# Transformer block with adaptive norm, latent attention and routed expert layer

A Trainium2 kernel in raw Bass, and a series of changes to it. Each change is traced through the code, then its result is given.

The kernel runs as a series of blocks in which the five engines each follow their own instruction stream. One block loops over 32 batch-head pairs for attention: the tensor engine fills PSUM, the scalar engine takes exponentials, the scalar, vector and GpSimd engines split the probabilities into fp16 parts, and `raw` and `rinv` carry a head's result to `o_n`. The next block projects `o_n`, adds it to `x1`, normalises, routes tokens and scatters rows to `xbuf`; the expert block then runs eight experts through double-buffered weights, and the last block gathers, gates and stores. Explicit semaphores order the engines, with counts that rise across all loop passes and are mostly written through `after`, `upto` and `past`. Some semaphores are raised by `sem_inc` before a loop, so that the first waits can pass.

## The inputs

The reference program's inputs, by name, type and shape:

~~~text
L0_attn_h_t: float32 [4, 1024, 256]
L0_attn_W_DQ: float32 [256, 32]
L0_attn_b_DQ: float32 [32]
L0_attn_W_UQ: float32 [32, 1024]
L0_attn_b_UQ: float32 [1024]
L0_attn_W_DKV: float32 [256, 32]
L0_attn_b_DKV: float32 [32]
L0_attn_W_UK: float32 [32, 1024]
L0_attn_b_UK: float32 [1024]
L0_attn_W_UV: float32 [32, 1024]
L0_attn_b_UV: float32 [1024]
L0_attn_W_QR: float32 [32, 256]
L0_attn_b_QR: float32 [256]
L0_attn_W_KR: float32 [256, 32]
L0_attn_b_KR: float32 [32]
L0_attn_W_O: float32 [1024, 256]
L0_attn_b_O: float32 [256]
L0_ffn_router_w: float32 [8, 256]
L0_ffn_w1: float32 [8, 256, 1024]
L0_ffn_b1: float32 [8, 1024]
L0_ffn_w2: float32 [8, 1024, 256]
L0_ffn_b2: float32 [8, 256]
L0_c: float32 [4, 256]
L0_wmod: float32 [256, 1536]
~~~

## The kernel

This version passes the check below. Parts that the changes do not touch are left out, as marked.

~~~python
from contextlib import ExitStack
import numpy as np
import concourse.bass as bass
from concourse import mybir
fp32 = mybir.dt.float32
fp16 = mybir.dt.float16
i32 = mybir.dt.int32
u32 = mybir.dt.uint32
ALU = mybir.AluOpType
ACT = mybir.ActivationFunctionType
AX = mybir.AxisListType
P = 128
B, S, D = 4, 1024, 256
H, DK, DC, DR = 8, 128, 32, 32
E, F = 8, 1024
N = B * S
CAP = -(-3 * N // (2 * E))
KD = D // P
ST = S // P
NT = N // P
SLOTS = E * CAP
ET = CAP // P
FT = F // P
HALF = 512
LR = DC + DR
QROWS = 3 * DC + 2
SCALE = float(DK + DR) ** -0.5
EPS = 1e-5
ALL = tuple(range(8))
CAST_ACT = (0, 3, 6)
CAST_POOL = (1, 2, 4, 5, 7)
SUB_POOL = (1, 3, 5, 7)
SUB_DVE = (0, 2, 4, 6)
def count_after(events, head, k):
    return (head + 1) * len(events) + events.index(k) + 1
def adaln_block(nc, h_t, W_DQ, b_DQ, W_UQ, b_UQ, W_DKV, b_DKV, W_UK, b_UK, W_UV, b_UV, W_QR, b_QR,
# ... lines 37 to 39 left out
    xbuf = nc.dram_tensor("xbuf", [SLOTS + P, D], fp32).ap()
    ybuf = nc.dram_tensor("ybuf", [SLOTS, D], fp32).ap()
    ctx = ExitStack()
    with ctx:
        def sem(name):
            return ctx.enter_context(nc.semaphore(name))
        def sb(scope, name, shape, dt=fp32):
            return scope.enter_context(nc.sbuf_tensor(name, shape, dt))
        def ps(scope, name, shape, dt=fp32):
            return scope.enter_context(nc.psum_tensor(name, shape, dt))
# ... lines 50 to 54 left out
        GA, SB_, CB, GB = range(4)
# ... lines 56 to 64 left out
        x1 = sb(ctx, "x1", [P, NT, D])
        slot_of = sb(ctx, "slot_of", [P, NT], u32)
        gate_of = sb(ctx, "gate_of", [P, NT])
        loads = sem("loads")
        zeroed = sem("zeroed")
        const_v = sem("const_v")
        def wait_apart(eng, *waits):
            waits = [(sm, value if isinstance(value, int) else eng.compute_val(value)) for sm, value in waits]
            eng.wait_ge(const_v, 1)
            for sm, value in waits:
                eng.wait_ge(sm, value)
        inner = ExitStack()
        KA = sb(inner, "KA", [P, N], fp16)
        KB = sb(inner, "KB", [LR + 2, N], fp16)
        CQ = sb(inner, "CQ", [QROWS, N], fp16)
        VV = sb(inner, "VV", [P, NT, P], fp16)
        GQ = sb(inner, "GQ", [QROWS, H, P], fp16)
# ... lines 82 to 105 left out
        G = sb(one, "G", [QROWS, H, P])
# ... lines 107 to 133 left out
        ALL_LOADS = 16 * (2 + 4 + 8 + 12 + 4 + 3)
        with nc.Block() as block:
            @block.sync
            def _(sp):
                for b in range(B):
                    sp.dma_start(xs[:, b * ST:(b + 1) * ST, :],
                                 x_tiles[:, b * ST:(b + 1) * ST, :]).then_inc(x_in, 16)
                sp.dma_start(wm[:], wmod.rearrange("(k p) n -> p k n", p=P)).then_inc(loads, 16)
                sp.dma_start(wo[:], W_O.rearrange("(h d) n -> d h n", d=DK)).then_inc(loads, 16)
                sp.wait_ge(const_v, 1)
                for n in range((SLOTS + P) // (7 * P)):
                    sp.dma_start(xbuf[n * 7 * P:(n + 1) * 7 * P, :].rearrange("(p r) d -> p (r d)", p=P),
                                 zeros[:]).then_inc(zeroed, 16)
                sp.wait_ge(zeroed, 16 * ((SLOTS + P) // (7 * P)))
            @block.scalar
            def _(ac):
                def load(dst, src):
                    ac.dma_start(dst, src).then_inc(loads, 16)
# ... lines 152 to 193 left out
            def _(pool):
                nc.gpsimd.memset(ident[:], 0.0).then_inc(const_p, 1)
                nc.gpsimd.memset(ident16[:], 0.0).then_inc(const_p, 1)
                nc.gpsimd.memset(upto16[:], 1.0).then_inc(const_p, 1)
                pool.wait_ge(const_p, 3)
                for m in (ident, ident16):
                    nc.gpsimd.affine_select(out=m[:], in_=m[:], compare_op=ALU.not_equal, fill=1.0, base=0,
                                            pattern=[[-1, P]], channel_multiplier=1).then_inc(const_p, 1)
                nc.gpsimd.affine_select(out=upto16[:], in_=upto16[:], compare_op=ALU.is_ge, fill=0.0, base=0,
                                        pattern=[[1, P]], channel_multiplier=-1).then_inc(const_p, 1)
                nc.gpsimd.iota(iota_i[:, 0:E], pattern=[[-1, E]], base=E, channel_multiplier=0).then_inc(const_p, 1)
                nc.gpsimd.iota(iota_i[:, E:2 * E], pattern=[[CAP, E]], base=0, channel_multiplier=0).then_inc(const_p, 1)
                nc.gpsimd.iota(iota_i[:, 2 * E:2 * E + 1], pattern=[[0, 1]], base=SLOTS, channel_multiplier=1).then_inc(const_p, 1)
                fills = ((ones16[:], 1.0), (onesrow[:], 1.0), (mz[:], 0.0), (raw[:], 1.0), (VV[:, :, 2 * DC:P], 1.0),
                         (KB[LR:LR + 2, :], -1.0), (CQ[3 * DC:QROWS, :], 1.0))
                for n, (dst, value) in enumerate(fills):
                    pool.wait_ge(const_p, 9 + n)
                    nc.gpsimd.memset(dst, value).then_inc(const_p, 1)
                for b in range(B):
                    pool.wait_ge(const_p, 16)
                    pool.wait_ge(const_v, 2)
                    pool.wait_ge(ln_var, b + 1)
                    nc.gpsimd.tensor_tensor(rstd[:], vare[:], minus_half[:], ALU.pow).then_inc(ln_rstd, 1)
# ... lines 217 to 385 left out
        o_n = latents.enter_context(nc.sbuf_tensor("o_n", [P, H // 2, N], fp32, side="right"))
        QA = sb(two, "QA", [P, 4, S], fp16)
        QB = sb(two, "QB", [LR + 2, 4, S], fp16)
# ... lines 389 to 414 left out
        HALVES = (0, 1)
        SIXTEEN = tuple(range(16))
        STEPS = (0, 1, 2)
        ONCE = (0,)
        def cast_of(k):
            return (cast_a, CAST_ACT) if k in CAST_ACT else (cast_p, CAST_POOL)
        def sub_of(k):
            return (sub_d, SUB_DVE) if k in SUB_DVE else (sub_p, SUB_POOL)
        def after(t, u, pair, k):
            events = pair[1]
            return 4 * len(events) * t + ((u + 1) * len(events) + events.index(k) + 1)
# ... lines 426 to 432 left out
        def ahead(u, k, n):
            return u + (k + n) // 8, (k + n) % 8
        def slots(body, t, head_range, k_range=ALL):
            for u in head_range:
                for k in k_range:
                    body(t, u, k)
        with nc.Block() as block:
            @block.tensor
            def _(te):
# ... lines 442 to 481 left out
                def values(t, u, k):
# ... lines 483 to 487 left out
                    for part, slots_of in ((prob_hi, 4), (prob_lo, 2)):
                        for f in HALVES:
                            last = mm(acc_ps[:, f * HALF:(f + 1) * HALF],
                                      VV[:, bass.ds(b * ST + k, 1), :].rearrange("p a c -> p (a c)"),
                                      part[:, k % slots_of, f * HALF:(f + 1) * HALF],
                                      start=k == 0 and part is prob_hi, stop=k == 7 and part is prob_lo)
                    last.then_inc(pv_done, 1)
                def look_ahead(t, u, k):
                    if k < 4:
# ... lines 497 to 502 left out
                def slot(t, u, k):
                    scores(t, *ahead(u, k, 2))
                    look_ahead(t, u, k)
                    values(t, u, k)
# ... lines 507 to 518 left out
            def _(ac):
                def exponentials(t, j, k):
                    ac.wait_ge(scores_ready, after(t, j, (0, ALL), k))
                    pj, pk = ahead(j, k, -4)
                    ac.wait_ge(sub_of(pk)[0], after(t, pj, sub_of(pk), pk))
                    nc.scalar.activation(prob[:, k % 4, :], st_ps[k % 2][:], ACT.Exp).then_inc(exp_done, 1)
                def query_high(t, j):
                    for f in HALVES:
                        ac.wait_ge(q_ready, after(t, j, (0, HALVES), f))
                        nc.scalar.activation(QA[:, j % 4, f * HALF:(f + 1) * HALF], x_ps[f][:], ACT.Copy).then_inc(qa_done, 1)
                def max_rows_out(t, j):
                    for f in HALVES:
                        ac.wait_ge(mrow_ready, after(t, j, (0, HALVES), f))
                        nc.scalar.activation(QB[LR:LR + 2, j % 4, f * HALF:(f + 1) * HALF], x_ps[f][LR:LR + 2, :],
                                             ACT.Copy).then_inc(mrow_done, 1)
                def round_probs(t, j, k):
                    pj, pk = ahead(j, k, -4)
                    ac.wait_ge(exp_done, after(t, j, (0, ALL), k))
                    ac.wait_ge(pv_done, after(t, pj, (0, ALL), pk))
                    nc.scalar.activation(prob_hi[:, k % 4, :], prob[:, k % 4, :], ACT.Copy).then_inc(cast_a, 1)
                def ahead_part(t, u, k):
                    if k == 4:
                        query_high(t, u + 2)
                        max_rows_out(t, u + 1)
                    if k >= 6 or u >= 0:
                        exponentials(t, *ahead(u, k, 2))
                    j, kk = ahead(u, k, 1)
                    if (k == 7 or u >= 0) and kk in CAST_ACT:
                        round_probs(t, j, kk)
                def slot(t, u, k):
                    ahead_part(t, u, k)
                    if k == 0:
                        ac.wait_ge(raw_done, after(t, u - 1, (0, ONCE), 0))
                        ac.wait_ge(norm_done, after(t, u - 2, (0, ONCE), 0))
                        nc.scalar.activation(rinv[:], raw[LR:P, :], ACT.Ln).then_inc(rinv_done, 1)
                        ac.wait_ge(rinv_done, after(t, u - 1, (0, HALVES), 0))
                        nc.scalar.activation(rinv[:], rinv[:], ACT.Exp, scale=-1.0).then_inc(rinv_done, 1)
                    if k == 7:
                        ac.wait_ge(pv_done, after(t, u, (0, ALL), 7))
                        ac.wait_ge(norm_done, after(t, u - 1, (0, ONCE), 0))
                        nc.scalar.activation(raw[:], acc_ps[:], ACT.Copy).then_inc(raw_done, 1)
                for sm, n in ((exp_done, 8), (cast_a, len(CAST_ACT)), (qa_done, 2), (mrow_done, 2), (raw_done, 1)):
                    ac.sem_inc(sm, n)
                query_high(0, 0)
                slots(ahead_part, 0, (-1,))
                with ac.Fori(0, B * H // 4) as t:
                    slots(slot, t, range(4))
                ac.wait_ge(raw_done, B * H + 1)
                nc.scalar.activation(rinv[:], raw[LR:P, :], ACT.Ln).then_inc(rinv_done, 1)
                ac.wait_ge(rinv_done, 2 * B * H + 1)
                nc.scalar.activation(rinv[:], rinv[:], ACT.Exp, scale=-1.0).then_inc(rinv_done, 1)
            @block.gpsimd
            def _(pool):
                def part(t, j, k):
                    pj, pk = ahead(j, k, -4)
                    if k in CAST_POOL:
                        wait_apart(pool, (exp_done, after(t, j, (0, ALL), k)), (pv_done, after(t, pj, (0, ALL), pk)))
                        nc.gpsimd.tensor_scalar(prob_hi[:, k % 4, :], prob[:, k % 4, :], 1.0, 1.0,
                                                ALU.mult, ALU.mult).then_inc(cast_p, 1)
                    if k in SUB_POOL:
                        pj, pk = ahead(j, k, -2)
                        pool.wait_ge(pv_done, after(t, pj, (0, ALL), pk))
                        pool.wait_ge(cast_of(k)[0], after(t, j, cast_of(k), k))
                        nc.gpsimd.tensor_tensor(prob_lo[:, k % 2, :], prob[:, k % 4, :], prob_hi[:, k % 4, :],
                                                ALU.subtract).then_inc(sub_p, 1)
                pool.sem_inc(cast_p, len(CAST_POOL))
                pool.sem_inc(sub_p, len(SUB_POOL))
                part(0, 0, 0)
                with pool.Fori(0, B * H // 4) as t:
                    slots(lambda t, u, k: part(t, *ahead(u, k, 1)), t, range(4))
            @block.vector
            def _(v):
# ... lines 591 to 596 left out
                def maxima(t, j, q):
                    for f in HALVES:
                        v.wait_ge(smax_ready, after(t, j, (0, SIXTEEN), 2 * q + f))
                        nc.vector.tensor_reduce(part_max[:, q, f:f + 1], x_ps[f][:], AX.X, ALU.max).then_inc(smax_done, 1)
# ... lines 601 to 608 left out
                def low_probs(t, j, k):
                    pj, pk = ahead(j, k, -2)
                    v.wait_ge(pv_done, after(t, pj, (0, ALL), pk))
                    v.wait_ge(cast_of(k)[0], after(t, j, cast_of(k), k))
                    nc.vector.tensor_tensor(prob_lo[:, k % 2, :], prob[:, k % 4, :], prob_hi[:, k % 4, :],
                                            ALU.subtract).then_inc(sub_d, 1)
                def normalise(t, u):
# ... lines 616 to 618 left out
                    nc.vector.tensor_tensor(o_n[r:r + LR, bass.ds(h >> 1, 1), bass.ds(b * S, S)].rearrange("p a n -> p (a n)"),
                                            raw[0:LR, :], rinv[:], ALU.mult).then_inc(norm_done, 1)
                def ahead_part(t, u, k):
                    if k < 4:
                        maxima(t, u + 1, k + 4)
                    if k == 3:
                        split_maxima(t, u + 1)
                    if k == 4:
                        query_low(t, u + 2)
                    if k >= 4:
                        maxima(t, u + 2, k - 4)
                    j, kk = ahead(u, k, 1)
                    if (k == 7 or u >= 0) and kk in SUB_DVE:
                        low_probs(t, j, kk)
                def slot(t, u, k):
                    ahead_part(t, u, k)
                    if k == 1:
                        normalise(t, u - 1)
# ... lines 637 to 645 left out
                nc.vector.tensor_tensor(o_n[LR:P, H // 2 - 1, (B - 1) * S:N], raw[0:LR, :], rinv[:],
                                        ALU.mult).then_inc(norm_done, 1)
        inner.close()
        three = ExitStack()
# ... lines 650 to 696 left out
        NROUTE = 27
        KR = tuple(range(NROUTE))
        def upto(t, u, n, k):
            return 2 * n * t + (u * n + k + 1)
        with nc.Block() as block:
            @block.scalar
            def _(ac):
                with ac.Fori(0, B // 2) as t:
                    for u in range(2):
                        for n in range(2 * ST):
                            if n < ST:
                                if n >= 2 or u:
                                    ac.wait_ge(projected, upto(t, u, ST, n - 2))
                                else:
                                    ac.wait_ge(projected, 2 * ST * t)
                                nc.scalar.activation(stage[:, n % 2, :, :], o_n[:, :, bass.ds((2 * t + u) * S + n * P, P)],
                                                     ACT.Copy).then_inc(staged, 1)
                            else:
                                m = n - ST
                                ac.wait_ge(turned, upto(t, u, ST, m))
                                nc.scalar.activation(hsT[:, m % 2, :, :], tr_ps[m % 2][:], ACT.Copy).then_inc(turned_out, 1)
                        ac.wait_ge(route, upto(t, u, NROUTE, 1))
                        nc.scalar.activation(ex[:], below[:], ACT.Exp).then_inc(exps3, 1)
            @block.gpsimd
            def _(pool):
                for b in range(B):
                    if b:
                        pool.wait_ge(biased, b)
                    nc.gpsimd.tensor_tensor(gbias[:], attn_bias[:], mod[:, b, GA, :], ALU.mult).then_inc(gbias_done, 1)
                    pool.wait_ge(gbias_done, b + 1)
                    nc.gpsimd.tensor_tensor(x1[:, b * ST:(b + 1) * ST, :], x1[:, b * ST:(b + 1) * ST, :],
                                            gbias[:].unsqueeze(1).broadcast_to([P, ST, D]), ALU.add).then_inc(biased, 1)
                with pool.Fori(0, B // 2) as t:
                    for u in range(2):
                        for g in range(2):
                            pool.wait_ge(var3_done, upto(t, u, 2, g))
                            nc.gpsimd.tensor_tensor(rstd3[:, 4 * g:4 * g + 4], var3[:, 4 * g:4 * g + 4],
                                                    minus_half[:, 0:4], ALU.pow).then_inc(rstd3_done, 1)
                            for n in range(4 * g, 4 * g + 4):
                                wait_apart(pool, (centred, upto(t, u, ST, n)))
                                nc.gpsimd.tensor_tensor(hs[:, u, n, :], hs[:, u, n, :],
                                                        mod[:, bass.ds(2 * t + u, 1), CB, :].rearrange("p a d -> p (a d)"),
                                                        ALU.mult).then_inc(modulated, 1)
                                wait_apart(pool, (modulated, upto(t, u, 2 * ST, 2 * n)))
                                nc.gpsimd.tensor_tensor(hs[:, u, n, :], hs[:, u, n, :],
                                                        mod[:, bass.ds(2 * t + u, 1), SB_, :].rearrange("p a d -> p (a d)"),
                                                        ALU.add).then_inc(modulated, 1)
                        pool.wait_ge(zeroed, 16 * ((SLOTS + P) // (7 * P)))
                        pool.wait_ge(route, upto(t, u, NROUTE, NROUTE - 1))
                        wait_apart(pool, (modulated, upto(t, u, 2 * ST, 2 * ST - 1)))
                        for n in range(ST):
                            nc.gpsimd.indirect_dma_start(
                                out=xbuf, out_offset=bass.IndirectOffsetOnAxis(ap=to_slot[:, u, n:n + 1], axis=0),
                                in_=hs[:, u, n, :], in_offset=None).then_inc(scattered[u], 16)
                for u in range(2):
                    pool.wait_ge(scattered[u], 16 * ST * B // 2)
            @block.vector
            def _(v):
                def centre(v, t, u, g):
                    v.wait_ge(rstd3_done, upto(t, u, 2, g))
                    for n in range(4 * g, 4 * g + 4):
                        nc.vector.tensor_scalar(hs[:, u, n, :],
                                                x1[:, bass.ds((2 * t + u) * ST + n, 1), :].rearrange("p a d -> p (a d)"),
                                                mv3[:, n, 0:1], rstd3[:, n:n + 1], ALU.subtract, ALU.mult).then_inc(centred, 1)
                def routing(v, t, u):
                    made = [0]
                    def step(ins, wait=True):
                        ins.then_inc(route, 1)
                        v.wait_ge(route, upto(t, u, NROUTE, made[0]))
                        made[0] += 1
                    def wide(ap):
                        return ap.unsqueeze(2).broadcast_to([P, ST, E])
                    rev_w = rev[:].unsqueeze(1).broadcast_to([P, ST, E])
                    first_w = first_slot[:].unsqueeze(1).broadcast_to([P, ST, E])
                    at = bass.ds((2 * t + u) * ST, ST)
                    V = nc.vector
                    v.wait_ge(logits, upto(t, u, ST, ST - 1))
                    step(V.tensor_reduce(top[:], lg_ps[:], AX.X, ALU.max))
                    v.wait_ge(exps3, 2 * t + u)
                    step(V.tensor_tensor(below[:], lg_ps[:], wide(top[:]), ALU.subtract))
                    step(V.scalar_tensor_tensor(ranked[:], below[:], 0.0, rev_w, ALU.is_equal, ALU.mult))
                    step(V.tensor_reduce(best[:], ranked[:], AX.X, ALU.max))
                    v.wait_ge(pos_ready, 2 * t + u)
                    step(V.tensor_tensor(onehot[:], rev_w, wide(best[:]), ALU.is_equal))
                    step(V.tensor_copy(cum[:, 0, :], cum[:, ST, :]))
                    for n in range(ST):
                        step(V.tensor_tensor(cum[:, n + 1, :], cum[:, n, :], onehot[:, n, :], ALU.add))
                    v.wait_ge(pos_ready, 2 * t + u + 1)
                    step(V.tensor_tensor(picked[:], pos_ps[:], onehot[:], ALU.mult))
                    step(V.tensor_reduce(pos[:], picked[:], AX.X, ALU.add))
                    step(V.tensor_tensor(ranked[:], first_w, onehot[:], ALU.mult))
                    step(V.tensor_reduce(start_of[:], ranked[:], AX.X, ALU.add))
                    step(V.tensor_scalar(kept[:], pos[:], float(CAP), None, ALU.is_le))
                    step(V.tensor_scalar(moved[:], pos[:], float(CAP), -1.0, ALU.min, ALU.add))
                    step(V.tensor_tensor(slot_f[:], moved[:], start_of[:], ALU.add))
                    step(V.tensor_copy(slot_of[:, at], slot_f[:]))
                    step(V.scalar_tensor_tensor(moved[:], slot_f[:], trash[:], kept[:], ALU.subtract, ALU.mult))
                    v.wait_ge(scattered[u], 16 * ST * t)
                    step(V.tensor_scalar(to_slot[:, u, :], moved[:], trash[:], None, ALU.add))
                    v.wait_ge(exps3, 2 * t + u + 1)
                    step(V.tensor_reduce(total[:], ex[:], AX.X, ALU.add))
                    step(V.reciprocal(recip[:], total[:]))
                    step(V.tensor_tensor(gate_of[:, at], recip[:], kept[:], ALU.mult))
                    assert made[0] == NROUTE
                nc.vector.memset(cum[:, ST, :], 0.0).then_inc(dve, 1)
                v.wait_ge(dve, 20)
                with v.Fori(0, B // 2) as t:
                    for u in range(2):
                        b = 2 * t + u
                        v.wait_ge(projected, upto(t, u, ST, -1))
                        nc.vector.tensor_tensor(projb[:], proj[:],
                                                mod[:, bass.ds(b, 1), GA, :].broadcast_to([P, H // 2, D]), ALU.mult).then_inc(scaled, 1)
                        v.wait_ge(scattered[u], 16 * ST * t)
                        v.wait_ge(biased, b + 1)
                        for g in range(2):
                            for n in range(4 * g, 4 * g + 4):
                                v.wait_ge(projected, upto(t, u, ST, n))
                                row = x1[:, bass.ds(b * ST + n, 1), :].rearrange("p a d -> p (a d)")
                                nc.vector.tensor_tensor(row, a_ps[n % 2][:, 0:D], row, ALU.add).then_inc(x1_done, 1)
                                wait_apart(v, (x1_done, upto(t, u, ST, n)))
                                nc.vector.bn_stats(st3[:, n, :], row).then_inc(stat3, 1)
                                wait_apart(v, (stat3, upto(t, u, 2 * ST, 2 * n)))
                                nc.vector.bn_aggr(mv3[:, n, :], st3[:, n, :]).then_inc(stat3, 1)
                            v.wait_ge(stat3, upto(t, u, 2 * ST, 8 * g + 7))
                            nc.vector.tensor_scalar(var3[:, 4 * g:4 * g + 4], mv3[:, 4 * g:4 * g + 4, 1], EPS, None,
                                                    ALU.add).then_inc(var3_done, 1)
                            if g == 1:
                                centre(v, t, u, 0)
# ... lines 825 to 827 left out
            def _(te):
                mm = nc.tensor.matmul
                def project(t, u, n):
                    te.wait_ge(staged, upto(t, u, ST, n))
                    if n == 0:
                        te.wait_ge(scaled, 2 * t + u + 1)
                    te.wait_ge(x1_done, upto(t, u, ST, n - 2) if (u or n >= 2) else 2 * ST * t)
                    for a in range(H // 2):
                        last = mm(a_ps[n % 2][:, 0:D], stage[:, n % 2, a, :], projb[:, a, :], start=a == 0, stop=a == H // 2 - 1)
                    last.then_inc(projected, 1)
                def turn(t, u, n):
                    te.wait_ge(modulated, upto(t, u, 2 * ST, 2 * n + 1))
                    te.wait_ge(turned_out, upto(t, u, ST, n - 2) if (u or n >= 2) else 2 * ST * t)
                    for k in range(KD):
                        last = nc.tensor.transpose(tr_ps[n % 2][:, k, :], hs[:, u, n, k * P:(k + 1) * P], ident[:])
                    last.then_inc(turned, 1)
                def route_logits(t, u, n):
                    te.wait_ge(turned_out, upto(t, u, ST, n))
                    if n == 0:
                        te.wait_ge(route, upto(t, u, NROUTE, 1 - NROUTE) if u else 2 * NROUTE * t)
                    for k in range(KD):
                        last = mm(lg_ps[:, n, :], hsT[:, n % 2, k, :], rwT[:, k, :], start=k == 0, stop=k == KD - 1)
                    last.then_inc(logits, 1)
                with te.Fori(0, B // 2) as t:
                    for u in range(2):
                        for n in range(ST):
                            project(t, u, n)
                        for n in range(ST):
                            turn(t, u, n)
                            if n:
                                route_logits(t, u, n - 1)
                        route_logits(t, u, ST - 1)
                        te.wait_ge(route, upto(t, u, NROUTE, 4 + 1 + ST))
                        flat = pos_ps[:].rearrange("p t e -> p (t e)")
                        mm(flat, upto16[:], onehot[:].rearrange("p t e -> p (t e)"), start=True, stop=False)
                        mm(flat, ones16[:], cum[:, 0:ST, :].rearrange("p t e -> p (t e)"), start=False, stop=True).then_inc(pos_ready, 1)
        three.close()
        latents.close()
# ... lines 866 to 881 left out
        NW = CAP // 2
# ... lines 883 to 902 left out
        R3, E8, S6 = (0, 1, 2), tuple(range(FT)), tuple(range(ET))
        def past(t, u, events, k):
            return 2 * len(events) * t + ((u + 1) * len(events) + events.index(k) + 1)
        def experts(body, eng):
            with eng.Fori(0, E // 2 - 1) as t:
                for u in range(2):
                    body(t, u, True)
            body(E // 2 - 1, 0, True)
            body(E // 2 - 1, 1, False)
        with nc.Block() as block:
            @block.sync
            def _(sp):
                def load(e, u):
                    one_e = lambda a: (a[bass.ds(e, 1)] if not isinstance(e, int) else a[e:e + 1]).rearrange("a p k f -> p (a k) f")
                    sp.dma_start(xb[:, u, :, :], one_e(xb_e)).then_inc(w_in[u], 16)
                    sp.dma_start(w1f[:, u, :, :], one_e(w1_e)).then_inc(w_in[u], 16)
                    sp.dma_start(w2f[:, u, :, :], one_e(w2_e)).then_inc(w_in[u], 16)
                def load_b2(e, u):
                    row = b2[bass.ds(e, 1), :] if not isinstance(e, int) else b2[e:e + 1, :]
                    sp.dma_start(b2w[:, u, :], row.broadcast_to([P, D])).then_inc(b2_in[u], 16)
                def store(t, u):
                    e = 2 * t + u
                    sp.wait_ge(y_out, past(t, u, S6, 5))
                    dst = (yb_e[bass.ds(e, 1)] if not isinstance(e, int) else yb_e[e:e + 1]).rearrange("a p k f -> p (a k) f")
                    sp.dma_start(dst, yo[:, u, :, :]).then_inc(y_stored, 16)
                for u in range(2):
                    load(u, u)
                    load_b2(u, u)
                with sp.Fori(0, E // 2 - 1) as t:
                    for u in range(2):
                        wait_apart(sp, (split_w, past(t, u, R3, 2)))
                        sp.wait_ge(split_v, past(t, u, (0, 1), 1))
                        sp.wait_ge(xt_ready, past(t, u, R3, 2))
                        load(2 * t + 2 + u, u)
                        store(t, u)
                        load_b2(2 * t + 2 + u, u)
                for u in range(2):
                    store(E // 2 - 1, u)
                sp.wait_ge(y_stored, 16 * E)
            @block.gpsimd
            def _(pool):
                def split(t, u):
                    t_, u_ = (t, u) if u < 2 else (t + 1, u - 2)
                    wait_apart(pool, (y_ready, past(t, u - 2, S6, 5)), (w_in[u % 2], 48 * (t_ + 1)))
                    nc.gpsimd.tensor_scalar(w1h[:, u % 2], w1f[:, u % 2], 1.0, 1.0, ALU.mult, ALU.mult).then_inc(split_w, 1)
                    nc.gpsimd.tensor_scalar(w2h[:, u % 2], w2f[:, u % 2], 1.0, 1.0, ALU.mult, ALU.mult).then_inc(split_w, 1)
                    pool.wait_ge(split_w, past(t, u, R3, 1))
                    nc.gpsimd.tensor_tensor(w2l[:, u % 2], w2f[:, u % 2], w2h[:, u % 2], ALU.subtract).then_inc(split_w, 1)
                pool.sem_inc(split_w, 3)
                split(0, 0)
                def body(t, u, more):
                    if more:
                        split(t, u + 1)
                experts(body, pool)
            @block.scalar
            def _(ac):
                def rows_high(t, u):
                    for r in R3:
                        ac.wait_ge(xt_ready, past(t, u, R3, r))
                        nc.scalar.activation(xh[:, u % 2, r * HALF:(r + 1) * HALF], xt_ps[r % 2][:], ACT.Copy).then_inc(xh_done, 1)
                def body(t, u, more):
                    for f in E8:
                        ac.wait_ge(up_ready, past(t, u, E8, f))
                        if f == 0:
                            ac.wait_ge(split_v, past(t, u, (0, 1), 1))
                        pu, pf = (u, f - 2) if f >= 2 else (u - 1, f + 6)
                        ac.wait_ge(act_split, past(t, pu, tuple(range(2 * FT)), 2 * pf + 1))
                        nc.scalar.activation(act_f[:, f % 2, :].rearrange("p (n c) -> p n c", n=2), g_ps4[f % 2][:, :, 0:NW],
                                             ACT.Gelu, bias=b1c[:, u, f:f + 1]).then_inc(gelu_done, 1)
                    if more:
                        rows_high(t, u + 1)
                for sm, n in ((xh_done, 3), (gelu_done, FT)):
                    ac.sem_inc(sm, n)
                rows_high(0, 0)
                experts(body, ac)
            @block.vector
            def _(v):
                def prepare(t, u):
                    t_, u_ = (t, u) if u < 2 else (t + 1, u - 2)
                    e = 2 * t + u
                    v.wait_ge(split_w, past(t, u, R3, 0))
                    nc.vector.tensor_tensor(w1l[:, u % 2], w1f[:, u % 2], w1h[:, u % 2], ALU.subtract).then_inc(split_v, 1)
                    v.wait_ge(gelu_done, past(t, u - 2, E8, 7))
                    src = b1T[:, bass.ds(e, 1), :] if not isinstance(e, int) else b1T[:, e:e + 1, :]
                    nc.vector.tensor_copy(b1c[:, u % 2, :], src.rearrange("p a f -> p (a f)")).then_inc(split_v, 1)
                def rows_low(t, u):
                    for r in R3:
                        v.wait_ge(xh_done, past(t, u, R3, r))
                        at = slice(r * HALF, (r + 1) * HALF)
                        nc.vector.tensor_tensor(xl[:, u % 2, at], xt_ps[r % 2][:], xh[:, u % 2, at], ALU.subtract).then_inc(xl_done, 1)
                def body(t, u, more):
                    steps = tuple(range(2 * FT))
                    for f in E8:
                        v.wait_ge(gelu_done, past(t, u, E8, f))
                        nc.vector.tensor_copy(act_h[:, f, :], act_f[:, f % 2, :]).then_inc(act_split, 1)
                        v.wait_ge(act_split, past(t, u, steps, 2 * f))
                        nc.vector.tensor_tensor(act_l[:, f, :], act_f[:, f % 2, :], act_h[:, f, :], ALU.subtract).then_inc(act_split, 1)
                    if more:
                        rows_low(t, u + 1)
                        prepare(t, u + 1)
                    v.wait_ge(b2_in[u], 16 * (t + 1))
                    v.wait_ge(y_stored, 32 * t)
                    for s in S6:
                        v.wait_ge(y_ready, past(t, u, S6, s))
                        nc.vector.tensor_tensor(yo[:, u, s, :], y_ps[s % 2][:, 0:D], b2w[:, u, :], ALU.add).then_inc(y_out, 1)
                for sm, n in ((split_v, 2), (xl_done, 3), (act_split, 2 * FT), (y_out, ET)):
                    v.sem_inc(sm, n)
                rows_low(0, 0)
                prepare(0, 0)
                experts(body, v)
            @block.tensor
            def _(te):
                mm = nc.tensor.matmul
                def turn(t, u):
                    t_, u_ = (t, u) if u < 2 else (t + 1, u - 2)
                    te.wait_ge(w_in[u % 2], 48 * (t_ + 1))
                    for r in R3:
                        pu, pr = (u, r - 2) if r >= 2 else (u - 1, r + 1 if r else 2)
                        te.wait_ge(xl_done, past(t, u, R3, r - 2) if r >= 2 else past(t, u - 1, R3, 2))
                        for n in range(4 * r, 4 * r + 4):
                            k, s = n // ET, n % ET
                            last = nc.tensor.transpose(xt_ps[r % 2][:, (n % 4) * P:(n % 4 + 1) * P],
                                                       xb[:, u % 2, s, k * P:(k + 1) * P], ident[:])
                        last.then_inc(xt_ready, 1)
                def body(t, u, more):
                    te.wait_ge(xl_done, past(t, u, R3, 2))
                    te.wait_ge(split_w, past(t, u, R3, 2))
                    te.wait_ge(split_v, past(t, u, (0, 1), 0))
                    for f in E8:
                        pu, pf = (u, f - 2) if f >= 2 else (u - 1, f + 6)
                        te.wait_ge(gelu_done, past(t, pu, E8, pf))
                        for w, x, i in ((w1h, xh, 0), (w1h, xl, 1), (w1l, xh, 2)):
                            for k in range(KD):
                                for n in range(2):
                                    last = mm(g_ps4[f % 2][:, n, 0:NW], w[:, u, k, f * P:(f + 1) * P],
                                              x[:, u, k * CAP + n * NW:k * CAP + (n + 1) * NW],
                                              start=i == 0 and k == 0, stop=i == 2 and k == KD - 1)
                        last.then_inc(up_ready, 1)
                    if more:
                        turn(t, u + 1)
                    for s in S6:
                        te.wait_ge(y_out, past(t, u, S6, s - 2) if s >= 2 else past(t, u - 1, S6, s + 4))
                        for f in E8:
                            if s == 0:
                                te.wait_ge(act_split, past(t, u, tuple(range(2 * FT)), 2 * f + 1))
                            for x, w, i in ((act_h, w2h, 0), (act_h, w2l, 1), (act_l, w2h, 2)):
                                last = mm(y_ps[s % 2][:, 0:D], x[:, f, s * P:(s + 1) * P], w[:, u, f, :],
                                          start=i == 0 and f == 0, stop=i == 2 and f == FT - 1)
                        last.then_inc(y_ready, 1)
                for sm, n in ((xt_ready, 3), (up_ready, FT), (y_ready, ET)):
                    te.sem_inc(sm, n)
                turn(0, 0)
                experts(body, te)
# ... lines 1056 to 1063 left out
        stored = [sem(f"stored{n}") for n in range(2)]
        with nc.Block() as block:
            @block.gpsimd
            def _(pool):
                with pool.Fori(0, B // 2) as t:
                    for u in range(2):
                        wait_apart(pool, (picked_s, 4 * t + 2 * u + 2), (stored[u], 16 * t))
                        for n in range(ST):
                            nc.gpsimd.indirect_dma_start(
                                out=yg[:, u, n, :], out_offset=None, in_=ybuf,
                                in_offset=bass.IndirectOffsetOnAxis(ap=from_slot[:, u, n:n + 1], axis=0)).then_inc(gathered[u], 16)
            @block.vector
            def _(v):
                def pick(t, u):
                    at = bass.ds((2 * t + u) * ST, ST)
                    nc.vector.tensor_copy(from_slot[:, u, :], slot_of[:, at]).then_inc(picked_s, 1)
                    nc.vector.tensor_copy(gate[:, u, :], gate_of[:, at]).then_inc(picked_s, 1)
                with v.Fori(0, B // 2) as t:
                    for u in range(2):
                        pick(t, u)
                    for u in range(2):
                        v.wait_ge(gathered[u], 16 * ST * (t + 1))
                        v.wait_ge(picked_s, 4 * t + 4)
                        for n in range(ST):
                            b = 2 * t + u
                            nc.vector.scalar_tensor_tensor(yg[:, u, n, :], yg[:, u, n, :], gate[:, u, n:n + 1],
                                                           mod[:, bass.ds(b, 1), GB, :].rearrange("p a d -> p (a d)"),
                                                           ALU.mult, ALU.mult).then_inc(gated, 1)
                            v.wait_ge(gated, 4 * ST * t + (2 * ST * u + 2 * n + 1))
                            nc.vector.tensor_tensor(yg[:, u, n, :], yg[:, u, n, :],
                                                    x1[:, bass.ds(b * ST + n, 1), :].rearrange("p a d -> p (a d)"),
                                                    ALU.add).then_inc(gated, 1)
            @block.sync
            def _(sp):
                with sp.Fori(0, B // 2) as t:
                    for u in range(2):
                        sp.wait_ge(gated, 4 * ST * t + 2 * ST * (u + 1))
                        sp.dma_start(out_tiles[:, bass.ds((2 * t + u) * ST, ST), :], yg[:, u, :, :]).then_inc(stored[u], 16)
                for u in range(2):
                    sp.wait_ge(stored[u], 16 * (B // 2))
        five.close()
NAMES = ["L0_attn_" + n for n in ("h_t", "W_DQ", "b_DQ", "W_UQ", "b_UQ", "W_DKV", "b_DKV", "W_UK", "b_UK", "W_UV",
                                  "b_UV", "W_QR", "b_QR", "W_KR", "b_KR", "W_O", "b_O")]
NAMES += ["L0_ffn_router_w", "L0_ffn_w1", "L0_ffn_b1", "L0_ffn_w2", "L0_ffn_b2", "L0_c", "L0_wmod"]
def kernel(**inputs):
    import concourse.bacc as bacc
# ... lines 1110 to 1112 left out
    for name in NAMES:
        a = np.ascontiguousarray(inputs[name])
        arrays["in_" + name] = a
        args.append(nc.dram_tensor("in_" + name, a.shape, mybir.dt.from_np(a.dtype), kind="ExternalInput").ap())
    result = nc.dram_tensor("out_0", (B, S, D), fp32, kind="ExternalOutput").ap()
# ... lines 1118 to 1121 left out
~~~

## The check

Each version is built for the chip and then run in the instruction-level simulator with its race detector on. The run must end, and the outputs must be finite and agree with the reference within bounds. A version can fail by a data race (a PSUM bank conflict among them), a semaphore race, a deadlock, NaN or inf, wrong values, a read of memory that it has not written, or a refusal by the build. The simulator fills memory that was never written with NaN and refuses most reads of bytes that still belong to an earlier tile.

## Change 1, to the kernel above

~~~diff
--- before.py
+++ after.py
@@ -776,12 +776,12 @@
                     step(V.tensor_tensor(below[:], lg_ps[:], wide(top[:]), ALU.subtract))
                     step(V.scalar_tensor_tensor(ranked[:], below[:], 0.0, rev_w, ALU.is_equal, ALU.mult))
                     step(V.tensor_reduce(best[:], ranked[:], AX.X, ALU.max))
-                    v.wait_ge(pos_ready, 2 * t + u)
+                    v.wait_ge(pos_ready, upto(t, u, 1, -1))
                     step(V.tensor_tensor(onehot[:], rev_w, wide(best[:]), ALU.is_equal))
                     step(V.tensor_copy(cum[:, 0, :], cum[:, ST, :]))
                     for n in range(ST):
                         step(V.tensor_tensor(cum[:, n + 1, :], cum[:, n, :], onehot[:, n, :], ALU.add))
-                    v.wait_ge(pos_ready, 2 * t + u + 1)
+                    v.wait_ge(pos_ready, upto(t, u, 1, 0))
                     step(V.tensor_tensor(picked[:], pos_ps[:], onehot[:], ALU.mult))
                     step(V.tensor_reduce(pos[:], picked[:], AX.X, ALU.add))
                     step(V.tensor_tensor(ranked[:], first_w, onehot[:], ALU.mult))
@@ -943,7 +943,8 @@
             def _(pool):
                 def split(t, u):
                     t_, u_ = (t, u) if u < 2 else (t + 1, u - 2)
-                    wait_apart(pool, (y_ready, past(t, u - 2, S6, 5)), (w_in[u % 2], 48 * (t_ + 1)))
+                    pool.wait_ge(y_ready, past(t, u - 2, S6, 5))
+                    pool.wait_ge(w_in[u % 2], 48 * (t_ + 1))
                     nc.gpsimd.tensor_scalar(w1h[:, u % 2], w1f[:, u % 2], 1.0, 1.0, ALU.mult, ALU.mult).then_inc(split_w, 1)
                     nc.gpsimd.tensor_scalar(w2h[:, u % 2], w2f[:, u % 2], 1.0, 1.0, ALU.mult, ALU.mult).then_inc(split_w, 1)
                     pool.wait_ge(split_w, past(t, u, R3, 1))
~~~

The change writes the two `pos_ready` counts through `upto` and replaces `wait_apart` in `split` with two direct waits. Two things are to be checked: whether `upto(t, u, 1, -1)` and `upto(t, u, 1, 0)` give the counts that `onehot` and `picked` need, and whether the direct waits on `y_ready` and `w_in` hold the write of `w1h` until its readers and loads have finished.

`upto(t, u, n, k)` returns `2 * n * t + (u * n + k + 1)`. With `n` at 1 this is 2t + u for `k` at -1 and 2t + u + 1 for `k` at 0. `pos_ready` gains one per batch, on the second matmul into `pos_ps`. Before `onehot` is overwritten for batch b = 2t + u, b increments are awaited. The TensorE page of the Trainium skill says matmuls complete in program order, so both matmuls of the previous batch have finished, the first of which reads `onehot`. `picked` waits for b + 1, when `pos_ps` holds this batch's positions.

In `split`, the `y_ready` count is 12t + 6u, or 6e for expert e = 2t + u. The tensor engine starts it at 6 and adds 6 per expert, so experts up to e - 2 are done, and e - 2 is the last user of this half of `w1h`. `w_in` gains 48 per set of three loads, and `48 * (t_ + 1)` covers this expert's set. The dropped `const_v` wait guarded nothing here: the GpSimd queue passed `pool.wait_ge(const_v, 2)` in the first block.

Verdict: it passes the check.

Result: the version passed the check.

## Change 2, to the kernel above

~~~diff
--- before.py
+++ after.py
@@ -68,11 +68,11 @@
         loads = sem("loads")
         zeroed = sem("zeroed")
         const_v = sem("const_v")
-        def wait_apart(eng, *waits):
-            waits = [(sm, value if isinstance(value, int) else eng.compute_val(value)) for sm, value in waits]
+        def wait_apart(eng, sm, value):
+            if not isinstance(value, int):
+                value = eng.compute_val(value)
             eng.wait_ge(const_v, 1)
-            for sm, value in waits:
-                eng.wait_ge(sm, value)
+            eng.wait_ge(sm, value)
         inner = ExitStack()
         KA = sb(inner, "KA", [P, N], fp16)
         KB = sb(inner, "KB", [LR + 2, N], fp16)
@@ -572,7 +572,8 @@
                 def part(t, j, k):
                     pj, pk = ahead(j, k, -4)
                     if k in CAST_POOL:
-                        wait_apart(pool, (exp_done, after(t, j, (0, ALL), k)), (pv_done, after(t, pj, (0, ALL), pk)))
+                        pool.wait_ge(exp_done, after(t, j, (0, ALL), k))
+                        wait_apart(pool, pv_done, after(t, pj, (0, ALL), pk))
                         nc.gpsimd.tensor_scalar(prob_hi[:, k % 4, :], prob[:, k % 4, :], 1.0, 1.0,
                                                 ALU.mult, ALU.mult).then_inc(cast_p, 1)
                     if k in SUB_POOL:
@@ -703,7 +704,7 @@
             def _(ac):
                 with ac.Fori(0, B // 2) as t:
                     for u in range(2):
-                        for n in range(2 * ST):
+                        for n in range(ST + 2):
                             if n < ST:
                                 if n >= 2 or u:
                                     ac.wait_ge(projected, upto(t, u, ST, n - 2))
@@ -711,8 +712,8 @@
                                     ac.wait_ge(projected, 2 * ST * t)
                                 nc.scalar.activation(stage[:, n % 2, :, :], o_n[:, :, bass.ds((2 * t + u) * S + n * P, P)],
                                                      ACT.Copy).then_inc(staged, 1)
-                            else:
-                                m = n - ST
+                            if n >= 2:
+                                m = n - 2
                                 ac.wait_ge(turned, upto(t, u, ST, m))
                                 nc.scalar.activation(hsT[:, m % 2, :, :], tr_ps[m % 2][:], ACT.Copy).then_inc(turned_out, 1)
                         ac.wait_ge(route, upto(t, u, NROUTE, 1))
@@ -733,17 +734,17 @@
                             nc.gpsimd.tensor_tensor(rstd3[:, 4 * g:4 * g + 4], var3[:, 4 * g:4 * g + 4],
                                                     minus_half[:, 0:4], ALU.pow).then_inc(rstd3_done, 1)
                             for n in range(4 * g, 4 * g + 4):
-                                wait_apart(pool, (centred, upto(t, u, ST, n)))
+                                wait_apart(pool, centred, upto(t, u, ST, n))
                                 nc.gpsimd.tensor_tensor(hs[:, u, n, :], hs[:, u, n, :],
                                                         mod[:, bass.ds(2 * t + u, 1), CB, :].rearrange("p a d -> p (a d)"),
                                                         ALU.mult).then_inc(modulated, 1)
-                                wait_apart(pool, (modulated, upto(t, u, 2 * ST, 2 * n)))
+                                wait_apart(pool, modulated, upto(t, u, 2 * ST, 2 * n))
                                 nc.gpsimd.tensor_tensor(hs[:, u, n, :], hs[:, u, n, :],
                                                         mod[:, bass.ds(2 * t + u, 1), SB_, :].rearrange("p a d -> p (a d)"),
                                                         ALU.add).then_inc(modulated, 1)
                         pool.wait_ge(zeroed, 16 * ((SLOTS + P) // (7 * P)))
                         pool.wait_ge(route, upto(t, u, NROUTE, NROUTE - 1))
-                        wait_apart(pool, (modulated, upto(t, u, 2 * ST, 2 * ST - 1)))
+                        wait_apart(pool, modulated, upto(t, u, 2 * ST, 2 * ST - 1))
                         for n in range(ST):
                             nc.gpsimd.indirect_dma_start(
                                 out=xbuf, out_offset=bass.IndirectOffsetOnAxis(ap=to_slot[:, u, n:n + 1], axis=0),
@@ -813,9 +814,9 @@
                                 v.wait_ge(projected, upto(t, u, ST, n))
                                 row = x1[:, bass.ds(b * ST + n, 1), :].rearrange("p a d -> p (a d)")
                                 nc.vector.tensor_tensor(row, a_ps[n % 2][:, 0:D], row, ALU.add).then_inc(x1_done, 1)
-                                wait_apart(v, (x1_done, upto(t, u, ST, n)))
+                                wait_apart(v, x1_done, upto(t, u, ST, n))
                                 nc.vector.bn_stats(st3[:, n, :], row).then_inc(stat3, 1)
-                                wait_apart(v, (stat3, upto(t, u, 2 * ST, 2 * n)))
+                                wait_apart(v, stat3, upto(t, u, 2 * ST, 2 * n))
                                 nc.vector.bn_aggr(mv3[:, n, :], st3[:, n, :]).then_inc(stat3, 1)
                             v.wait_ge(stat3, upto(t, u, 2 * ST, 8 * g + 7))
                             nc.vector.tensor_scalar(var3[:, 4 * g:4 * g + 4], mv3[:, 4 * g:4 * g + 4, 1], EPS, None,
@@ -930,7 +931,7 @@
                     load_b2(u, u)
                 with sp.Fori(0, E // 2 - 1) as t:
                     for u in range(2):
-                        wait_apart(sp, (split_w, past(t, u, R3, 2)))
+                        wait_apart(sp, split_w, past(t, u, R3, 2))
                         sp.wait_ge(split_v, past(t, u, (0, 1), 1))
                         sp.wait_ge(xt_ready, past(t, u, R3, 2))
                         load(2 * t + 2 + u, u)
@@ -943,7 +944,8 @@
             def _(pool):
                 def split(t, u):
                     t_, u_ = (t, u) if u < 2 else (t + 1, u - 2)
-                    wait_apart(pool, (y_ready, past(t, u - 2, S6, 5)), (w_in[u % 2], 48 * (t_ + 1)))
+                    pool.wait_ge(y_ready, past(t, u - 2, S6, 5))
+                    pool.wait_ge(w_in[u % 2], 48 * (t_ + 1))
                     nc.gpsimd.tensor_scalar(w1h[:, u % 2], w1f[:, u % 2], 1.0, 1.0, ALU.mult, ALU.mult).then_inc(split_w, 1)
                     nc.gpsimd.tensor_scalar(w2h[:, u % 2], w2f[:, u % 2], 1.0, 1.0, ALU.mult, ALU.mult).then_inc(split_w, 1)
                     pool.wait_ge(split_w, past(t, u, R3, 1))
@@ -1067,7 +1069,8 @@
             def _(pool):
                 with pool.Fori(0, B // 2) as t:
                     for u in range(2):
-                        wait_apart(pool, (picked_s, 4 * t + 2 * u + 2), (stored[u], 16 * t))
+                        pool.wait_ge(picked_s, 4 * t + 2 * u + 2)
+                        wait_apart(pool, stored[u], 16 * t)
                         for n in range(ST):
                             nc.gpsimd.indirect_dma_start(
                                 out=yg[:, u, n, :], out_offset=None, in_=ybuf,
~~~

The change makes `wait_apart` take one semaphore, adapts its callers, and interleaves the scalar engine's copies into `hsT` with those into `stage`. Two things are to be checked: whether the order of `staged` and `turned` waits lets the scalar and tensor engines both advance through `project` and `turn`, and whether each rewritten caller of `wait_apart` still waits for every count it needs.

With `range(ST + 2)`, the scalar engine writes `stage` for `n` at 0, 1 and 2, which brings `staged` to 3. Still in the turn for `n` at 2, it enters `if n >= 2` with `m` at 0 and waits for `turned` at `upto(0, 0, ST, 0)`, which is 1. The tensor engine's batch runs `project` for all eight `n` before its first `turn`. `project(0, 0, 3)` waits for `staged` at 4.

The circle follows. `staged` reaches 4 only with the copy for `n` at 3, which stands behind the `turned` wait. `turned` reaches 1 only in `turn(0, 0, 0)`, which stands behind `project` 3 to 7. `staged` stays at 3 and `turned` at 0. The vector engine then waits for a fourth `projected`, and GpSimd for `var3_done`.

The rewritten callers keep their counts. `part` waits for `exp_done` and then `pv_done`, `split` for `y_ready` and `w_in`, and the gathers for `picked_s` and `stored[u]`; the rest passed a single pair already. The order of `stage` and `hsT` copies alone stops the kernel.

Verdict: it deadlocks.

Result: the version deadlocked.

~~~text
DeadlockException: Deadlock detected!
simulate(): machine quiescent with 7 timeline(s) still parked — deadlock:
  Core 0: PE waits for ACT, ACT waits for PE.
  The program has branches, so an instruction said to be still to come may never run.
  Core 0: PE is stuck at I-4366 (EventSemaphore, just before kernel.py:837): staged (Sem140) is 3 and must be >= 4. ACT I-3169 (Activation, kernel.py:713) adds 1 on each pass of its loop, and ACT is stuck in that loop at I-3189; 15 more instructions would add to it.
  Core 0: ACT is stuck at I-3189 (Activation, kernel.py:718): turned (Sem148) is 0 and must be >= 1. PE I-4410 (Matmult, kernel.py:843) would add 1, but comes 32 instructions after I-4366, where PE is stuck; 15 more instructions would add to it.
[cut]
~~~

## Change 3, to the kernel above

~~~diff
--- before.py
+++ after.py
@@ -943,7 +943,8 @@
             def _(pool):
                 def split(t, u):
                     t_, u_ = (t, u) if u < 2 else (t + 1, u - 2)
-                    wait_apart(pool, (y_ready, past(t, u - 2, S6, 5)), (w_in[u % 2], 48 * (t_ + 1)))
+                    pool.wait_ge(y_ready, past(t, u - 2, S6, 5))
+                    pool.wait_ge(w_in[u % 2], 48 * (t_ + 1))
                     nc.gpsimd.tensor_scalar(w1h[:, u % 2], w1f[:, u % 2], 1.0, 1.0, ALU.mult, ALU.mult).then_inc(split_w, 1)
                     nc.gpsimd.tensor_scalar(w2h[:, u % 2], w2f[:, u % 2], 1.0, 1.0, ALU.mult, ALU.mult).then_inc(split_w, 1)
                     pool.wait_ge(split_w, past(t, u, R3, 1))
~~~

The change replaces the `wait_apart` call in `split` with direct waits on `y_ready` and `w_in`, without the wait on `const_v`. Two things are to be checked: whether the `y_ready` wait keeps `w1h`, `w2h` and `w2l` from being overwritten while the tensor engine reads them, and whether the `w_in` wait ensures that `w1f` and `w2f` have landed in each pass.

`past(t, u - 2, S6, 5)` works out to 12t + 6u, which is 6e for expert e = 2t + u. The tensor engine raises `y_ready` by 6 before its loop and adds one for each of six output tiles per expert. A count of 6e therefore means that experts up to e - 2 have finished. Expert e - 2 used the same half of `w1h`, `w2h` and `w2l`; its last increment sits on its last matmul, and matmuls complete in program order. The vector engine's read of `w1h` for `w1l` precedes those matmuls through their `split_v` wait. So no reader of the half remains.

Each `load` issues three DMAs of 16 on `w_in[u]`, or 48. `split(t, 2)` uses half 0 with `t_` at t + 1 and asks for 48(t + 2): the set loaded before the loop and those of passes 0 to t. The next set for a half waits for `split_w` of the current one, so no later load can fill the count.

The omitted `const_v` wait asked for 1, and this queue passed `pool.wait_ge(const_v, 2)` in the first block. The two remaining waits stand in sequence before `w1h` is written.

Verdict: it passes the check.

Result: the version passed the check.
